# Cross-attention: both head-group pairs of a batch attended in the following batch's trip, with the vector work reordered to match

A Trainium2 kernel in raw Bass, reviewed for correctness before it was run.

## The reference

~~~python
import numpy as np
import jax
import jax.numpy as jnp
def _softmax(x, axis=-1):
    return jax.nn.softmax(x, axis=axis)
def _gelu(x):
    return jax.nn.gelu(x, approximate=True)
def _silu(x):
    return jax.nn.silu(x)
def _sigmoid(x):
    return jax.nn.sigmoid(x)
def _layernorm(x, axis=-1, eps=1e-05):
    m = jnp.mean(x, axis=axis, keepdims=True)
    v = jnp.var(x, axis=axis, keepdims=True)
    return (x - m) / jnp.sqrt(v + eps)
def _scatter_add(tgt, idx, src, axis=0):
    return tgt.at[idx].add(src)
def _segment_sum(src, seg, n):
    return jax.ops.segment_sum(src, seg, n)
kernel_name = 'mk_decoder_postln_d1_seqx_r4_a64233'
def setup_inputs(seed: int=0):
    np.random.seed(seed)
    _w = jnp.asarray
    def _rec_inputs():
        import jax
        import jax.numpy as jnp
        _rk = jax.random.key(seed)
        x = -0.0003929 + 0.9999 * jax.random.normal(jax.random.fold_in(_rk, 1), (32, 112, 512), jnp.float32)
        _lenS = 112 - jax.random.randint(jax.random.fold_in(_rk, 7), (32,), 0, max(1, 112 // 4) + 1, jnp.int32)
        _lenS2 = 375 - jax.random.randint(jax.random.fold_in(_rk, 8), (32,), 0, max(1, 375 // 4) + 1, jnp.int32)
        _ctx_2048P = jax.random.normal(jax.random.fold_in(_rk, 11), (32, 16, 512), jnp.float32)
        _ctx_2048c = jax.random.dirichlet(jax.random.fold_in(_rk, 511), 0.3 * jnp.ones((16,), jnp.float32), (32, 375))
        _ctx_2048t = jnp.einsum('bsk,bkd->bsd', _ctx_2048c, _ctx_2048P)
        _ctx_2048t = _ctx_2048t * jax.lax.rsqrt(jnp.mean(jnp.square(_ctx_2048t)) + 1e-12) * 0.953939
        ctx_2048 = -0.000514642 + 1.00011 * (_ctx_2048t + 0.3 * jax.random.normal(jax.random.fold_in(_rk, 611), (32, 375, 512), jnp.float32))
        _validS = jnp.arange(112)[None, :] < _lenS[:, None]
        _validS2 = jnp.arange(375)[None, :] < _lenS2[:, None]
        _causal = jnp.tril(jnp.ones((112, 112), dtype=bool))
        mask_BxS2_ik0 = jnp.where(jnp.broadcast_to(_validS2[:, :], (32, 375)), 0, 1).astype(jnp.int32)
        return (x, ctx_2048, mask_BxS2_ik0)
    x, ctx_2048, mask_BxS2_ik0 = _rec_inputs()
    def _L0_attn_setup():
        import jax, jax.numpy as jnp
        import numpy as np
        HIDDEN = 512
        KEY = 512
        EPS = 1e-05
        key = jax.random.key(seed)
        k1, k2, k3 = jax.random.split(key, 3)
        B, S = (4, 512)
        x = jax.random.normal(k1, (B, S, HIDDEN), dtype=jnp.float32)
        bq = 1.0 / np.sqrt(HIDDEN)
        qkv = jax.random.uniform(k2, (HIDDEN, KEY * 3), minval=-bq, maxval=bq, dtype=jnp.float32)
        bo = 1.0 / np.sqrt(KEY)
        o_proj = jax.random.uniform(k3, (KEY, HIDDEN), minval=-bo, maxval=bo, dtype=jnp.float32)
        gamma = jnp.ones((HIDDEN,), dtype=jnp.float32)
        beta = jnp.zeros((HIDDEN,), dtype=jnp.float32)
        return {'x': x, 'qkv': qkv, 'o_proj': o_proj, 'gamma': gamma, 'beta': beta}
    _L0_attn_all = _L0_attn_setup()
    _L0_attn_in = {k: v for k, v in _L0_attn_all.items() if k in ('qkv', 'o_proj', 'gamma', 'beta')}
    del _L0_attn_all
    def _L0_xattn_setup():
        import jax, jax.numpy as jnp
        import numpy as np
        import math
        H = 512
        NH = 16
        HD = H // NH
        EPS_LN = 1e-05
        RES_SCALE_MAX = 0.3
        def _nan_clean(x, lim=10000.0):
            return jnp.nan_to_num(x, nan=0.0, posinf=lim, neginf=-lim)
        key = jax.random.key(seed)
        ks = jax.random.split(key, 12)
        B, S, T = (4, 512, 64)
        std = 1.0 / math.sqrt(H)
        return {'hidden_states': jax.random.normal(ks[0], (B, S, H), jnp.float32), 'audio_tokens': jax.random.normal(ks[1], (B, T, H), jnp.float32), 'attention_mask': jax.random.randint(ks[2], (B, T), 0, 2, jnp.int32), 'Wq': jax.random.normal(ks[3], (H, H), jnp.float32) * std, 'bq': jnp.zeros((H,), jnp.float32), 'Wk': jax.random.normal(ks[4], (H, H), jnp.float32) * std, 'bk': jnp.zeros((H,), jnp.float32), 'Wv': jax.random.normal(ks[5], (H, H), jnp.float32) * std, 'bv': jnp.zeros((H,), jnp.float32), 'Wo': jax.random.normal(ks[6], (H, H), jnp.float32) * std, 'bo': jnp.zeros((H,), jnp.float32), 'ln_gamma': jnp.ones((H,), jnp.float32), 'ln_beta': jnp.zeros((H,), jnp.float32), 'residual_scale': jnp.float32(0.05)}
    _L0_xattn_all = _L0_xattn_setup()
    _L0_xattn_in = {k: v for k, v in _L0_xattn_all.items() if k in ('Wq', 'bq', 'Wk', 'bk', 'Wv', 'bv', 'Wo', 'bo', 'ln_gamma', 'ln_beta', 'residual_scale')}
    del _L0_xattn_all
    def _L0_ffn_setup():
        import jax, jax.numpy as jnp
        import numpy as np
        QMAX = 127.0
        EPS = 1e-08
        def _quant_per_tensor(x):
            scale = jnp.maximum(jnp.max(jnp.abs(x)) / QMAX, EPS)
            q = jnp.clip(jnp.round(x / scale), -QMAX, QMAX).astype(jnp.int8)
            return (q, scale)
        def _quant_per_channel(w):
            scale = jnp.maximum(jnp.max(jnp.abs(w), axis=1) / QMAX, EPS)
            q = jnp.clip(jnp.round(w / scale[:, None]), -QMAX, QMAX).astype(jnp.int8)
            return (q, scale)
        def _dyn_quant_linear(x, w, b):
            qx, sx = _quant_per_tensor(x)
            qw, sw = _quant_per_channel(w)
            acc = jnp.matmul(qx.astype(jnp.int32), qw.T.astype(jnp.int32))
            return acc.astype(jnp.float32) * (sx * sw) + b
        key = jax.random.key(seed)
        k1, k2, k3, k4, k5 = jax.random.split(key, 5)
        B, S, H, I = (4, 512, 512, 2048)
        hidden_state = jax.random.normal(k1, (B, S, H), dtype=jnp.float32)
        w1 = jax.random.normal(k2, (I, H), dtype=jnp.float32) * (1.0 / np.sqrt(H))
        b1 = jax.random.normal(k3, (I,), dtype=jnp.float32) * 0.02
        w2 = jax.random.normal(k4, (H, I), dtype=jnp.float32) * (1.0 / np.sqrt(I))
        b2 = jax.random.normal(k5, (H,), dtype=jnp.float32) * 0.02
        return {'hidden_state': hidden_state, 'w1': w1, 'b1': b1, 'w2': w2, 'b2': b2}
    _L0_ffn_all = _L0_ffn_setup()
    _L0_ffn_in = {k: v for k, v in _L0_ffn_all.items() if k in ('w1', 'b1', 'w2', 'b2')}
    del _L0_ffn_all
    return {'x': x, 'ctx_2048': ctx_2048, 'mask_BxS2_ik0': mask_BxS2_ik0, 'L0_attn_qkv': _L0_attn_in['qkv'], 'L0_attn_o_proj': _L0_attn_in['o_proj'], 'L0_attn_gamma': _L0_attn_in['gamma'], 'L0_attn_beta': _L0_attn_in['beta'], 'L0_xattn_Wq': _L0_xattn_in['Wq'], 'L0_xattn_bq': _L0_xattn_in['bq'], 'L0_xattn_Wk': _L0_xattn_in['Wk'], 'L0_xattn_bk': _L0_xattn_in['bk'], 'L0_xattn_Wv': _L0_xattn_in['Wv'], 'L0_xattn_bv': _L0_xattn_in['bv'], 'L0_xattn_Wo': _L0_xattn_in['Wo'], 'L0_xattn_bo': _L0_xattn_in['bo'], 'L0_xattn_ln_gamma': _L0_xattn_in['ln_gamma'], 'L0_xattn_ln_beta': _L0_xattn_in['ln_beta'], 'L0_xattn_residual_scale': _L0_xattn_in['residual_scale'], 'L0_ffn_w1': _L0_ffn_in['w1'], 'L0_ffn_b1': _L0_ffn_in['b1'], 'L0_ffn_w2': _L0_ffn_in['w2'], 'L0_ffn_b2': _L0_ffn_in['b2']}
def reference(x, ctx_2048, mask_BxS2_ik0, L0_attn_qkv, L0_attn_o_proj, L0_attn_gamma, L0_attn_beta, L0_xattn_Wq, L0_xattn_bq, L0_xattn_Wk, L0_xattn_bk, L0_xattn_Wv, L0_xattn_bv, L0_xattn_Wo, L0_xattn_bo, L0_xattn_ln_gamma, L0_xattn_ln_beta, L0_xattn_residual_scale, L0_ffn_w1, L0_ffn_b1, L0_ffn_w2, L0_ffn_b2):
    import jax
    import jax.numpy as jnp
    def _L0_attn_ref(x, qkv, o_proj, gamma, beta):
        import jax, jax.numpy as jnp
        import numpy as np
        HIDDEN = 512
        KEY = 512
        EPS = 1e-05
        residual = x
        mu = jnp.mean(x, axis=-1, keepdims=True)
        var = jnp.mean((x - mu) ** 2, axis=-1, keepdims=True)
        x_norm = (x - mu) / jnp.sqrt(var + EPS) * gamma + beta
        q = x_norm @ qkv[:, :KEY]
        k = x_norm @ qkv[:, KEY:2 * KEY]
        v = x_norm @ qkv[:, 2 * KEY:]
        scale = 1.0 / jnp.sqrt(jnp.float32(KEY))
        scores = jnp.einsum('bsk,btk->bst', q, k) * scale
        S_len = x.shape[1]
        causal = jnp.tril(jnp.ones((S_len, S_len), dtype=bool))
        scores = jnp.where(causal[None], scores, -jnp.inf)
        attn = jax.nn.softmax(scores, axis=-1)
        out = attn @ v
        out = out @ o_proj
        return out + residual
    def _L0_xattn_ref(hidden_states, audio_tokens, attention_mask, Wq, bq, Wk, bk, Wv, bv, Wo, bo, ln_gamma, ln_beta, residual_scale):
        import jax, jax.numpy as jnp
        import numpy as np
        import math
        H = 512
        NH = 16
        HD = H // NH
        EPS_LN = 1e-05
        RES_SCALE_MAX = 0.3
        def _nan_clean(x, lim=10000.0):
            return jnp.nan_to_num(x, nan=0.0, posinf=lim, neginf=-lim)
        B, S, _ = hidden_states.shape
        T = audio_tokens.shape[1]
        hs = _nan_clean(hidden_states).astype(jnp.float32)
        at = _nan_clean(audio_tokens).astype(jnp.float32)
        def proj(x, W, b, L):
            y = x @ W.T + b
            return y.reshape(B, L, NH, HD).transpose(0, 2, 1, 3)
        q = _nan_clean(proj(hs, Wq, bq, S))
        k = _nan_clean(proj(at, Wk, bk, T))
        v = _nan_clean(proj(at, Wv, bv, T))
        scale = max(math.sqrt(HD), 1e-08)
        scores = jnp.einsum('bhsd,bhtd->bhst', q, k) / scale
        scores = jnp.clip(scores, -50.0, 50.0)
        scores = jnp.nan_to_num(scores, nan=0.0, posinf=50.0, neginf=-50.0)
        attend = (attention_mask.astype(jnp.float32) > 0.5)[:, None, None, :]
        scores = jnp.where(attend, scores, -10000.0)
        scores = jnp.clip(scores, -50.0, 50.0)
        probs = jax.nn.softmax(scores, axis=-1)
        probs = jnp.nan_to_num(probs, nan=0.0, posinf=1.0, neginf=0.0)
        probs = probs / (probs.sum(axis=-1, keepdims=True) + 1e-08)
        ctx = jnp.einsum('bhst,bhtd->bhsd', probs, v)
        ctx = ctx.transpose(0, 2, 1, 3).reshape(B, S, H)
        delta = _nan_clean(ctx @ Wo.T + bo)
        rs = jnp.clip(residual_scale, 0.0, RES_SCALE_MAX)
        delta = rs * delta
        mu = delta.mean(axis=-1, keepdims=True)
        var = jnp.mean((delta - mu) ** 2, axis=-1, keepdims=True)
        delta = (delta - mu) / jnp.sqrt(var + EPS_LN) * ln_gamma + ln_beta
        return delta
    def _L0_ffn_ref(hidden_state, w1, b1, w2, b2):
        import jax, jax.numpy as jnp
        import numpy as np
        QMAX = 127.0
        EPS = 1e-08
        def _quant_per_tensor(x):
            scale = jnp.maximum(jnp.max(jnp.abs(x)) / QMAX, EPS)
            q = jnp.clip(jnp.round(x / scale), -QMAX, QMAX).astype(jnp.int8)
            return (q, scale)
        def _quant_per_channel(w):
            scale = jnp.maximum(jnp.max(jnp.abs(w), axis=1) / QMAX, EPS)
            q = jnp.clip(jnp.round(w / scale[:, None]), -QMAX, QMAX).astype(jnp.int8)
            return (q, scale)
        def _dyn_quant_linear(x, w, b):
            qx, sx = _quant_per_tensor(x)
            qw, sw = _quant_per_channel(w)
            acc = jnp.matmul(qx.astype(jnp.int32), qw.T.astype(jnp.int32))
            return acc.astype(jnp.float32) * (sx * sw) + b
        h = _dyn_quant_linear(hidden_state, w1, b1)
        h = jax.nn.gelu(h, approximate=False)
        return _dyn_quant_linear(h, w2, b2)
    x = _layernorm(x + _L0_attn_ref(x, L0_attn_qkv, L0_attn_o_proj, L0_attn_gamma, L0_attn_beta), axis=-1)
    x = _layernorm(x + _L0_xattn_ref(x, ctx_2048, mask_BxS2_ik0, L0_xattn_Wq, L0_xattn_bq, L0_xattn_Wk, L0_xattn_bk, L0_xattn_Wv, L0_xattn_bv, L0_xattn_Wo, L0_xattn_bo, L0_xattn_ln_gamma, L0_xattn_ln_beta, L0_xattn_residual_scale), axis=-1)
    x = _layernorm(x + _L0_ffn_ref(x, L0_ffn_w1, L0_ffn_b1, L0_ffn_w2, L0_ffn_b2), axis=-1)
    return x
_drawn_inputs = setup_inputs
def setup_inputs(seed=0):
    import zlib
    import numpy as np
    out = dict(_drawn_inputs(seed))
    spreads = {'L0_attn_gamma': (1.0, 0.6),
     'L0_attn_beta': (0.0, 0.267),
     'L0_xattn_bq': (0.0, 0.1),
     'L0_xattn_bk': (0.0, 0.8),
     'L0_xattn_bv': (0.0, 0.1),
     'L0_xattn_bo': (0.0, 0.1),
     'L0_xattn_ln_gamma': (1.0, 0.2),
     'L0_xattn_ln_beta': (0.0, 0.1)}
    factors = {'L0_ffn_b2': 3.508}
    for name, (base, spread) in spreads.items():
        noise = np.random.default_rng([zlib.crc32(name.encode()), seed]).standard_normal(out[name].shape)
        drawn = base * np.exp(spread * noise) if base else spread * noise
        out[name] = jnp.asarray(drawn.astype(out[name].dtype))
    for name, factor in factors.items():
        out[name] = (out[name] * factor).astype(out[name].dtype)
    return out
~~~

## The kernel before

This version passed the check below.

Parts that the change does not touch are left out, as marked.

~~~python
from contextlib import ExitStack
import concourse.bass as bass
from concourse import mybir
F32 = mybir.dt.float32
F32R = mybir.dt.float32r
BF16 = mybir.dt.bfloat16
I32 = mybir.dt.int32
ALU = mybir.AluOpType
ACT = mybir.ActivationFunctionType
AX_X = mybir.AxisListType.X
AX_XY = mybir.AxisListType.XY
B, S, D = 32, 112, 512
T = 375
TP = 376
P = 128
C = D // P
GB = 4
NG = B // GB
GT = GB * S
HD = 32
NJ = P // HD
TC = 3
TW = T // TC
HID = 2048
M = HID // P
EPS = 1e-5
QMAX = 127.0
QEPS = 1e-8
ROUND = 12582912.0
E50 = 5.184705528587072e21
EM50 = 1.9287498479639178e-22
XSCALE = float(HD) ** -0.5
ASCALE = float(D) ** -0.5
RES = 4
UT = 2
PASSES = ((0, 0), (0, 1), (1, 0))
LEFT = {}
# ... lines 38 to 51 left out
class Names:
    def __init__(self, nc, ctx, tag):
        self.nc, self.ctx, self.tag = nc, ctx, tag
    def sb(self, name, shape, dt=F32):
        return self.ctx.enter_context(self.nc.sbuf_tensor(f"{self.tag}_{name}", shape, dt))
    def banks(self, name, n, dt=F32, width=512):
        return [self.ctx.enter_context(self.nc.psum_tensor(f"{self.tag}_{name}{i}", [P, width], dt)) for i in range(n)]
    def sem(self, name):
        if self.tag == "sa":
            LEFT.setdefault("counts", []).append(self.nc.alloc_semaphore(name=f"{self.tag}_{name}"))
            return LEFT["counts"][-1]
        return self.ctx.enter_context(self.nc.semaphore(f"{self.tag}_{name}"))
def row(ap, n=S):
    return ap.rearrange("(a d) -> a d", a=1).broadcast_to([n, ap.shape[0]])
def self_attention(nc, x, wqT, wkT, wvT, wo, gamma, beta, xwq, xbq, w1, w2, xw, ctxT, tokens, wraw, wA, wZ, wQ, w1q, w2q, sw1, sw2, x1_d, q_d):
# ... lines 67 to 72 left out
    with ExitStack() as ctx:
# ... lines 74 to 122 left out
        LAST = NG - 1
# ... lines 124 to 514 left out
        def _(pe):
            def product(out, lhs, rhs, done, late=None):
                order = [(c, k) for c in range(C) for k in range(3)] if late is None else [(c, k) for k in range(3) for c in range(C)]
                for i, (c, k) in enumerate(order):
                    l, r = (PASSES if late is None else ((0, 0), (1, 0), (0, 1)))[k]
                    if late is not None and k == 0:
                        pe.wait_ge(x1hi_ok, late - 3 + c)
                    if late is not None and r == 1 and c == 0:
                        pe.wait_ge(x1lo_ok, late)
                    mm = nc.tensor.matmul(out, lhs(l, c), rhs(r, c), start=i == 0, stop=i == len(order) - 1)
# ... lines 525 to 660 left out
def cross_attention(nc, ctxT, maskT, craw, w, bk, bv, bo, ln_gamma, ln_beta, rscale, x1_d, q_d, x2_d, x2_first, amax):
    later = ExitStack()
    x2_out = [later.enter_context(nc.semaphore(f"left_x2_out{p}")) for p in range(2)]
    LEFT.update(later=later, x2_out=x2_out)
    with ExitStack() as ctx:
        n = Names(nc, ctx, "xa")
        NT = B * S // P
# ... lines 668 to 683 left out
        CR = 2
# ... lines 685 to 690 left out
        bSC = ctx.enter_context(nc.psum_tensor("xa_bSC", [P, NJ, 512], F32))
# ... lines 692 to 707 left out
        NFIRST, NSMALL = 4, 3
        Q3 = 3 * HD
        def last(b):
            return isinstance(b, int) and b == B - 1
        def first(b):
            return isinstance(b, int) and b == 0
        def tile_of(b):
# ... lines 715 to 724 left out
        def pair_bank(b, h):
            return bPV[0] if last(b) and h == 3 else bPV[h // 2]
        def value_columns(h):
            return slice(h % 2 * S, (h % 2 + 1) * S)
# ... lines 729 to 736 left out
        def _(sp):
# ... lines 738 to 742 left out
            def result(t):
                if t is not None:
                    sp.wait_ge(amax_ok, t + 1)
                    sp.dma_start(x2_v[t], x1[t % 2][:]).then_inc(x2_out[t % 2], 16)
# ... lines 747 to 753 left out
            def body(b, par, pair):
                if not (isinstance(b, int) and b >= B - 2):
                    sp.wait_ge(clo_ok, b + 1)
                    sp.dma_start(craw, ctxT[b + 2]).then_inc(c_in, 16)
                if not last(b):
                    wait(sp, sc_done, 3 * b)
                    queries(b + 1, 1 - par)
                t = tile_of(b)
                if t is not None:
                    wait(sp, x2_out[t % 2], 16 * (t // 2))
                    sp.dma_start(x1[t % 2][:], x1_v[t]).then_inc(x1_in[t % 2], 16)
# ... lines 765 to 771 left out
        def _(pool):
# ... lines 773 to 792 left out
            def body(b, par, pair):
                tail = tile_of(b - 1)
                for h in range(C):
                    if not (last(b) and h >= 2):
                        pool.wait_ge(pr_ok, 12 * b + 3 * h + 3)
                        wait(pool, ps_ok, 4 * b + h)
# ... lines 799 to 802 left out
                        nc.gpsimd.tensor_tensor(psum[:, :, value_columns(h)], psum01[:], third(h, 2), ALU.add).then_inc(ps_ok, 1)
                    if h == 0 and tail is not None:
                        x1_beta(tail)
                    if h == 1 and tail is not None:
                        norm(tail)
                if tail is not None and not last(b):
                    norm2(tail)
            every(body)
# ... lines 811 to 815 left out
        def _(act):
# ... lines 817 to 848 left out
            def body(b, par, pair):
# ... lines 850 to 857 left out
                probabilities(b, 2)
                if last(b):
                    attended_high(0)
                    attended_high(1)
# ... lines 862 to 868 left out
            for i, ints, bank in w2_blocks:
                act.wait_ge(w2_turn, i + 1)
                nc.scalar.copy(ints, bank.rearrange("p (m o) -> p m o", m=M2)).then_inc(w2_ok, 1)
        @block.vector
        def _(dve):
            def split_low(b, par):
                dve.wait_ge(chi_ok, b)
                nc.vector.tensor_tensor(cx[par][1], craw, cx[par][0].bitcast(F32), ALU.subtract).then_inc(clo_ok, 1)
            dve.wait_ge(bk_in, 16 * NFIRST)
            nc.vector.tensor_copy(keep[:], mask[:]).then_inc(top_ok, 1)
            dve.wait_ge(top_ok, 1)
            nc.vector.tensor_scalar(keep[:], keep[:], 0.5, E50, ALU.is_gt, ALU.mult).then_inc(top_ok, 1)
            dve.wait_ge(top_ok, 2)
            nc.vector.tensor_scalar(keep[:], keep[:], EM50, None, ALU.max).then_inc(top_ok, 1)
            nc.vector.tensor_scalar(rs[:], rsc[:], 0.0, 0.3, ALU.max, ALU.min).then_inc(top_ok, 1)
            dve.wait_ge(top_ok, 4)
            nc.vector.tensor_tensor(rs2[:], rs[:], rs[:], ALU.mult).then_inc(top_ok, 1)
            dve.wait_ge(top_ok, 5)
            def output_weights(c):
                dve.wait_ge(wo_in, 16)
                nc.vector.tensor_copy(w["o"][0][:, c, :], wraw_o[:, c, :]).then_inc(wo_ok, 1)
                dve.wait_ge(wo_ok, 2 * c + 1)
                nc.vector.tensor_tensor(w["o"][1][:, c, :], wraw_o[:, c, :], w["o"][0][:, c, :].bitcast(F32), ALU.subtract).then_inc(wo_ok, 1)
            def high_part(b, h):
                for lo, size, to in pieces(b):
                    hi = nc.vector.tensor_scalar(cT[0][:, h, to:to + size], at[:, h % 2 * S + lo:h % 2 * S + lo + size], bvt[:, h:h + 1], None, ALU.add)
                hi.then_inc(cthi_ok, 1)
            def low_part(b, h):
                dve.wait_ge(cthi_ok, 4 * b + h + 1)
                for lo, size, to in pieces(b):
                    low = nc.vector.scalar_tensor_tensor(out=cT[1][:, h, to:to + size], in0=at[:, h % 2 * S + lo:h % 2 * S + lo + size],
                                                         scalar=bvt[:, h:h + 1], in1=cT[0][:, h, to:to + size].bitcast(F32),
                                                         op0=ALU.add, op1=ALU.subtract)
                low.then_inc(ctlo_ok, 1)
            def attended(b, p):
                q, bank = 2 * b + p, bPV[p]
                if first(b) and p == 0:
                    dve.wait_ge(q_out, 16 * (NG + 1))
                dve.wait_ge(sum_done, q + 1)
                nc.vector.reciprocal(rinv, bank[:, 2 * S:4 * S]).then_inc(ri_ok, 1)
                dve.wait_ge(ri_ok, q + 1)
                nc.vector.tensor_tensor(at, bank[:, 0:2 * S], rinv, ALU.mult).then_inc(at_ok, 1)
                if p == 0:
                    wait(dve, o_done, ((b + 1) * S - 1) // P - CR + 1)
                dve.wait_ge(at_ok, q + 1)
                for h in (2 * p, 2 * p + 1):
                    if not last(b):
                        high_part(b, h)
                for h in (2 * p, 2 * p + 1):
                    low_part(b, h)
            def attended_one(h):
                q, bank = 2 * (B - 1) + h - 1, pair_bank(B - 1, h)
                dve.wait_ge(sum_done, q + 1)
                nc.vector.reciprocal(rinv[:, value_columns(h)], bank[:, sum_columns(h)]).then_inc(ri_ok, 1)
                dve.wait_ge(ri_ok, q + 1)
                nc.vector.tensor_tensor(at[:, value_columns(h)], bank[:, value_columns(h)], rinv[:, value_columns(h)], ALU.mult).then_inc(at_ok, 1)
                dve.wait_ge(at_ok, q + 1)
                high_part(B - 1, h)
                low_part(B - 1, h)
            def last_norm1():
                t, o = NT - 1, bKV[1][:, 0:D]
                dve.wait_ge(o_done, t + 1)
                nc.vector.bn_stats(st1[:], o).then_inc(st_ok, 1)
                dve.wait_ge(st_ok, t + 1)
                dve.sem_inc(agg_go)
                nc.vector.bn_aggr(mv1[:], st1[:]).then_inc(mv_ok, 1)
                dve.wait_ge(mv_ok, t + 1)
                nc.vector.tensor_scalar(ve[:], mv1[:, 1:2], rs2[:, 0:1], EPS, ALU.mult, ALU.add).then_inc(ve_ok, 1)
                dve.wait_ge(y2_ok, t)
                nc.vector.scalar_tensor_tensor(out=dl, in0=o, scalar=mv1[:, 0:1], in1=gam[:], op0=ALU.subtract,
                                               op1=ALU.mult).then_inc(y_ok, 1)
            def result_sum(t):
                dve.wait_ge(rstd_ok, t + 1)
                nc.vector.tensor_tensor(rr[:], rstd[:], rs[:], ALU.mult).then_inc(rr_ok, 1)
                dve.wait_ge(rr_ok, t + 1)
                dve.wait_ge(y_ok, t + 1)
                dve.wait_ge(x1b_ok, t + 1)
                nc.vector.scalar_tensor_tensor(out=x1[t % 2][:], in0=dl, scalar=rr[:, 0:1], in1=x1[t % 2][:], op0=ALU.mult,
                                               op1=ALU.add).then_inc(y2_ok, 1)
            def result_moments(t, mv, ve2):
                dve.wait_ge(y2_ok, t + 1)
                nc.vector.bn_stats(st[:], x1[t % 2][:]).then_inc(st2_ok, 1)
                dve.wait_ge(st2_ok, t + 1)
                dve.sem_inc(agg_go)
                nc.vector.bn_aggr(mv[:], st[:]).then_inc(mv2_ok, 1)
                dve.wait_ge(mv2_ok, t + 1)
                nc.vector.tensor_scalar(ve2[:], mv[:, 1:2], EPS, None, ALU.add).then_inc(ve2_ok, 1)
            def result_norm(t, mv, rstd2):
                dve.wait_ge(rstd2_ok, t + 1)
                nc.vector.tensor_scalar(x1[t % 2][:], x1[t % 2][:], mv[:, 0:1], rstd2[:, 0:1], ALU.subtract, ALU.mult).then_inc(x2_ok, 1)
            def result_max(t):
                dve.wait_ge(x2_ok, t + 1)
                nc.vector.tensor_reduce(rows[:, t:t + 1], x1[t % 2][:], AX_X, ALU.max,
                                        apply_absolute_value=True).then_inc(amax_ok, 1)
            def tail1(t, mv=mv, st=st):
                if t == 0:
                    dve.wait_ge(small_in, 16 * NSMALL)
                    dve.wait_ge(q_out, 16 * (NG + 1))
                dve.wait_ge(o_done, t + 1)
                nc.vector.tensor_tensor(dl, bKV[1][:, 0:D], bot[:], ALU.add).then_inc(dl_ok, 1)
                dve.wait_ge(dl_ok, t + 1)
                nc.vector.bn_stats(st[:], dl).then_inc(st_ok, 1)
                dve.wait_ge(st_ok, t + 1)
                dve.sem_inc(agg_go)
                nc.vector.bn_aggr(mv[:], st[:]).then_inc(mv_ok, 1)
                dve.wait_ge(mv_ok, t + 1)
                nc.vector.tensor_scalar(ve[:], mv[:, 1:2], rs2[:, 0:1], EPS, ALU.mult, ALU.add).then_inc(ve_ok, 1)
                nc.vector.scalar_tensor_tensor(out=dl, in0=dl, scalar=mv[:, 0:1], in1=gam[:], op0=ALU.subtract,
                                               op1=ALU.mult).then_inc(y_ok, 1)
            def tail2(t):
                dve.wait_ge(rstd_ok, t + 1)
                nc.vector.tensor_tensor(rr[:], rstd[:], rs[:], ALU.mult).then_inc(rr_ok, 1)
                dve.wait_ge(rr_ok, t + 1)
                dve.wait_ge(y_ok, t + 1)
                dve.wait_ge(x1b_ok, t + 1)
                nc.vector.scalar_tensor_tensor(out=x1[t % 2][:], in0=dl, scalar=rr[:, 0:1], in1=x1[t % 2][:], op0=ALU.mult,
                                               op1=ALU.add).then_inc(y2_ok, 1)
                dve.wait_ge(y2_ok, t + 1)
                nc.vector.bn_stats(st[:], x1[t % 2][:]).then_inc(st2_ok, 1)
                dve.wait_ge(st2_ok, t + 1)
                dve.sem_inc(agg_go)
                nc.vector.bn_aggr(mv[:], st[:]).then_inc(mv2_ok, 1)
                dve.wait_ge(mv2_ok, t + 1)
                nc.vector.tensor_scalar(ve2[:], mv[:, 1:2], EPS, None, ALU.add).then_inc(ve2_ok, 1)
            def tail3(t):
                dve.wait_ge(rstd2_ok, t + 1)
                nc.vector.tensor_scalar(x1[t % 2][:], x1[t % 2][:], mv[:, 0:1], rstd2[:, 0:1], ALU.subtract, ALU.mult).then_inc(x2_ok, 1)
                dve.wait_ge(x2_ok, t + 1)
                nc.vector.tensor_reduce(rows[:, t:t + 1], x1[t % 2][:], AX_X, ALU.max,
                                        apply_absolute_value=True).then_inc(amax_ok, 1)
            def row_maxima(column, of):
                nc.vector.tensor_copy(amax[0:Q3, column:column + 1], of[0:Q3])
                nc.vector.tensor_copy(amax[0:P - Q3, column + 1:column + 2], of[Q3:P])
            def limits(b, block):
                for i, (h, t0, size, slot) in enumerate(score_pieces[block]):
                    dve.wait_ge(exp_ok, 6 * b + 2 * block + i + 1)
                    for t in range(t0, t0 + size):
                        nc.vector.tensor_scalar(third(h, t), third(h, t), EM50, keep[:, b * TC + t:b * TC + t + 1], ALU.max, ALU.min).then_inc(pr_ok, 1)
            def body(b, par, pair):
                tail = tile_of(b - 1)
                limits(b, 0)
                if not first(b):
                    attended(b - 1, 1)
                if not last(b):
                    split_low(b + 1, 1 - par)
                limits(b, 1)
                if first(b):
                    output_weights(0)
                    output_weights(1)
                if tail is not None:
                    tail1(tail)
                limits(b, 2)
                if first(b):
                    output_weights(2)
                    output_weights(3)
                attended(b, 0)
                if tail is not None and not last(b):
                    tail2(tail)
                    tail3(tail)
            nc.vector.memset(amax[:], 0.0)
            every(body)
            attended_one(C - 2)
            attended_one(C - 1)
            result_sum(NT - 2)
            last_norm1()
            result_sum(NT - 1)
            result_moments(NT - 2, mv1, ve2)
            result_moments(NT - 1, mv, ve3)
            result_norm(NT - 2, mv1, rstd2)
            result_max(NT - 2)
            dve.wait_ge(amax_ok, NT - 1)
            nc.vector.tensor_reduce(top[:], rows[:, 0:NT - 1], AX_X, ALU.max).then_inc(top_ok, 1)
            dve.wait_ge(top_ok, 6)
            row_maxima(0, top)
            result_norm(NT - 1, mv, rstd3)
            result_max(NT - 1)
            dve.wait_ge(amax_ok, NT)
            row_maxima(2, rows[:, NT - 1:NT])
        @block.tensor
        def _(pe):
            def keys(b, par, m):
                wait(pe, k_ok, 4 * b + m)
                for c in range(C):
                    for k, (l, r) in enumerate(PASSES):
                        mm = nc.tensor.matmul(bKV[0][:, 0:TP], w["k"][l][:, c, m * P:(m + 1) * P], cx[par][r][:, c, :],
                                              start=c == 0 and k == 0, stop=c == C - 1 and k == 2)
                mm.then_inc(k_done, 1)
            def values(b, par, t):
                wait(pe, v_ok, 3 * b + t)
                if t == 0:
                    wait(pe, clo_ok, b)
                    wait(pe, dl_ok, tiles_done(b - 2))
                for c in range(C):
                    for k, (l, r) in enumerate(PASSES):
                        mm = nc.tensor.matmul(bKV[1][0:TW, 0:D], cx[par][l][:, c, t * TW:(t + 1) * TW], w["v"][r][:, c, :],
                                              start=c == 0 and k == 0, stop=c == C - 1 and k == 2)
                mm.then_inc(v_done, 1)
            def output(b, chunks=range(C)):
                t = tile_of(b)
                own = slice(t % CR * P, t % CR * P + P)
                if not last(b):
                    pe.wait_ge(ctlo_ok, 4 * b + 4)
                if t == 0:
                    pe.wait_ge(wo_ok, 2 * C)
                if chunks[0] == 0:
                    wait(pe, dl_ok, t)
                    pe.wait_ge(v_ok, 3 * B if last(b) else 3 * b + 6)
                    if last(b):
                        pe.wait_ge(one_ok, 1)
                        nc.tensor.matmul(bKV[1][:, 0:D], one, bot[0:1, :], start=True, stop=False)
                for c in chunks:
                    if last(b):
                        pe.wait_ge(ctlo_ok, 4 * b + c + 1)
                    for k, (l, r) in enumerate(PASSES):
                        mm = nc.tensor.matmul(bKV[1][:, 0:D], cT[l][:, c, own], w["o"][r][:, c, :],
                                              start=c == 0 and k == 0 and not last(b), stop=c == C - 1 and k == 2)
                if chunks[-1] == C - 1:
                    mm.then_inc(o_done, 1)
            pe.wait_ge(const_ok, 2)
            values(0, 0, 0)
            keys(0, 0, 0)
            values(0, 0, 1)
            keys(0, 0, 1)
            def attend(b, par, h):
                s, bank = 4 * b + h, pair_bank(b, h)
                if h == 0:
                    pe.wait_ge(v_ok, 3 * b + 3)
                pe.wait_ge(pr_ok, 3 * s + 3)
                if h % 2 == 0:
                    wait(pe, at_ok, 2 * b + h // 2 - 1)
                elif last(b) and h == 3:
                    pe.wait_ge(at_ok, 2 * b + 1)
                for t in range(TC):
                    for j in range(NJ):
                        mm = nc.tensor.matmul(bank[j * HD:(j + 1) * HD, value_columns(h)], v[par][:, t, h * P + j * HD:h * P + (j + 1) * HD],
                                              pr[h][:, j, t * S:(t + 1) * S], start=t == 0, stop=t == TC - 1)
                mm.then_inc(pv_done, 1)
            def sums(b, p):
                pe.wait_ge(ps_ok, 4 * b + 2 * p + 2)
                for j in range(NJ):
                    mm = nc.tensor.matmul(bPV[p][j * HD:(j + 1) * HD, 2 * S:4 * S], ones[0:TW, :], psum[:, j, :], start=True, stop=True)
                mm.then_inc(sum_done, 1)
            def sums_one(h):
                for t in range(TC):
                    for j in range(NJ):
                        mm = nc.tensor.matmul(pair_bank(B - 1, h)[j * HD:(j + 1) * HD, sum_columns(h)], ones[0:TW, :], pr[h][:, j, t * S:(t + 1) * S],
                                              start=t == 0, stop=t == TC - 1)
                mm.then_inc(sum_done, 1)
            def scores(b, par, block):
                if block == 0:
                    pe.wait_ge(q_in[par], 8 * (b - par) + 16)
                pe.wait_ge(k_ok, 4 * b + block + 2)
                wait(pe, exp_ok, 6 * b + 2 * block)
                for i in range(TC + 1):
                    h, t = divmod((TC + 1) * block + i, TC)
                    for j in range(NJ):
                        own = slice(j * HD, (j + 1) * HD)
                        mm = nc.tensor.matmul(bSC[0:TW, j, i * S:(i + 1) * S], kf[own, h, t * TW:(t + 1) * TW], qf[par][own, h, :],
                                              start=True, stop=True)
                mm.then_inc(sc_done, 1)
            def attend_pair(b, par, p):
                for h in (2 * p, 2 * p + 1):
                    attend(b, par, h)
                sums(b, p)
            def body(b, par, pair):
                scores(b, par, 0)
                if third_value(b):
                    keys(b, par, 2)
                if not first(b):
                    attend_pair(b - 1, 1 - par, 1)
                if third_value(b) == 0:
                    keys(b, par, 2)
                    values(b, par, 2)
                scores(b, par, 1)
                keys(b, par, 3)
                if third_value(b):
                    values(b, par, 2)
                if tile_of(b - 1) is not None:
                    output(b - 1)
                scores(b, par, 2)
                attend_pair(b, par, 0)
                if not last(b):
                    for t in range(2):
                        keys(b + 1, 1 - par, t)
                        values(b + 1, 1 - par, t)
            every(body)
            attend(B - 1, 1, C - 2)
            sums_one(C - 2)
            output(B - 1, range(0, 2))
            attend(B - 1, 1, C - 1)
            sums_one(C - 1)
            output(B - 1, range(2, C))
            pe.wait_ge(const_ok, 4)
            pe.wait_ge(exp_ok, 6 * B)
            for i, ints, bank in w2_blocks:
                wait(pe, w2_ok, i - NJ + 1)
                for m in range(M2):
                    mm = nc.tensor.transpose(bank[:, m * P:(m + 1) * P], ints[:, m, :], identb[:])
                mm.then_inc(w2_turn, 1)
    LEFT["stays"].close()
def ffn(nc, w1q, w2q, sw1, sw2, b1, b2, x2_d, x2_first, amax, h_d, out):
    with ExitStack() as ctx:
        n = Names(nc, ctx, "ff")
        HALF = RES * GT
        hr = n.sb("hr", [P, M, HALF])
        Q4, M2 = M // 4, M // 2
        hs = n.sb("hs", [P, 2, Q4 * GT])
        TU = UT * P
        NU = B * S // TU
        NUH = HALF // TU
        acc = [w1q[:, p, :].bitcast(F32).rearrange("p (j d) -> p j d", j=UT) for p in range(3)]
        MA = 10
        PIECES = ((0, 1), (1, 2), (2, 4), (4, 8), (8, 12), (12, 16))
        ident, identf, ones = n.sb("ident", [P, P], BF16), n.sb("identf", [P, P]), n.sb("ones", [P, P])
        xt1 = n.sb("xt1", [P, GB, D])
        xt = [x2_first, xt1[0:S]]
        xr = [xt1[:, UT * p:UT * p + UT, :] for p in range(2)]
        xqs = n.sb("xqs", [P, GB * D], BF16)
        xq = xqs[0:S].rearrange("s (b d) -> s b d", b=GB)
        xqT = [n.sb(f"xqT{p}", [P, C, GT], BF16) for p in range(2)]
        hq = n.sb("hq", [P, 2, M, TU], BF16)
        W = Q4 * GT
        hqf = hq[:].rearrange("p u m t -> p (u m t)")
        ring = [hqf[:, 0:2 * W].bitcast(F32), hqf[:, 2 * W:4 * W].bitcast(F32), hs[:, 0, :], hs[:, 1, :]]
        b1t, b2t, s2 = n.sb("b1", [P, M]), n.sb("b2", [P, D]), n.sb("s2", [P, D])
        diag = s2[:].rearrange("p (c q) -> p c q", c=C)
        s1x = n.sb("s1x", [P, M])
        xm = n.sb("xm", [P, 4])
        spread = n.sb("spread", [P, P])
        hm, hx = n.sb("hm", [P, NG * 4 + 2]), n.sb("hx", [P, 4])
        warm = n.sb("warm", [P, 1])
        magic, minus, half = n.sb("magic", [P, 1]), n.sb("minus", [P, 1]), n.sb("half", [P, GB])
        both = xqs[:].bitcast(F32)
        y = [both[:, 0:D], both[:, D:2 * D]]
        st, mv, ve, rstd = n.sb("st", [P, UT, 6]), n.sb("mv", [P, UT, 2]), n.sb("ve", [P, UT]), n.sb("rstd", [P, 3, UT])
        nmean, shift = n.sb("nmean", [P, UT]), n.sb("shift", [P, 3, UT])
        bF = n.banks("bF", 8)
        turn = [bF[4 + k][:].bitcast(BF16) for k in range(C)]
        small_in, b2_in, x_in = n.sem("small_in"), n.sem("b2_in"), [n.sem(f"x_in{p}") for p in range(2)]
        zero_ok, const_ok = n.sem("zero_ok"), n.sem("const_ok")
        xm_ok, xsp_ok, xt_all, xs_ok = n.sem("xm_ok"), n.sem("xsp_ok"), n.sem("xt_all"), n.sem("xs_ok")
        diag_ok, row_done, row_ok = n.sem("diag_ok"), n.sem("row_done"), n.sem("row_ok")
        xra_ok, xr_ok, xq_ok, xt_done, xqT_ok = n.sem("xra_ok"), n.sem("xr_ok"), n.sem("xq_ok"), n.sem("xt_done"), n.sem("xqT_ok")
        xqa_ok, xqTa_ok = n.sem("xqa_ok"), n.sem("xqTa_ok")
        FIRST = ((0, slice(0, D)), (1, slice(0, D)), (2, slice(0, D // 2)))
        OTHER = ((3, slice(0, D)), (2, slice(D // 2, D)))
        h_done, h_ok, hm_ok, h_out = n.sem("h_done"), n.sem("h_ok"), n.sem("hm_ok"), [n.sem(f"h_out{k}") for k in range(4)]
        hsp_ok, ht_all, hall_ok, hsc_ok = n.sem("hsp_ok"), n.sem("ht_all"), n.sem("hall_ok"), n.sem("hsc_ok")
        h_in, hrnd_ok, hq_ok = [n.sem(f"h_in{i}") for i in range(NUH)], n.sem("hrnd_ok"), [n.sem(f"hq_ok{i}") for i in range(2)]
        q_used, x2_in = n.sem("q_used"), [n.sem(f"x2_in{p}") for p in range(2)]
        y_ok, y2_ok, st_ok, mv_ok, ve_ok, rstd_ok, o_ok, o_out = (n.sem("y_ok"), n.sem("y2_ok"), n.sem("st_ok"), n.sem("mv_ok"),
                                                                   n.sem("ve_ok"), n.sem("rstd_ok"), n.sem("o_ok"), [n.sem(f"o_out{p}") for p in range(3)])
        x2b_ok, pow_ok, o_last = n.sem("x2b_ok"), n.sem("pow_ok"), n.sem("o_last")
        block = ctx.enter_context(nc.Block())
        x_v = x2_d.rearrange("(g b) s d -> g s b d", b=GB)
        xr_v = x2_d.rearrange("b s d -> (b s) d").rearrange("(u j p) d -> u p j d", j=UT, p=P)
        out_v = out.rearrange("b s d -> (b s) d").rearrange("(u j p) d -> u p j d", j=UT, p=P)
        h_v = h_d.rearrange("g k p w -> (g k p w)").rearrange("(p m t) -> p m t", p=P, m=M)
        def last(g):
            return isinstance(g, int) and g == NG - 1
        def round_tokens(eng, on, g, par):
            wait(eng, x_in[par], 8 * (g - par) + (16 if par else 0))
            for j in range(GB):
                on.tensor_scalar(xt[par][:, j, :], xt[par][:, j, :], xm[0:S, 3:4], ROUND, ALU.mult, ALU.add).then_inc(xr_ok, 1)
            wait(eng, xt_done, 4 * g)
            for j in range(GB):
                eng.wait_ge(xr_ok, 4 * g + j)
                on.tensor_scalar(xq[:, j, :], xt[par][:, j, :], -ROUND, None, ALU.add).then_inc(xq_ok, 1)
        def hidden_part(u, lo, hi):
            i = u % NUH
            return hr[:, lo:hi, i * TU:(i + 1) * TU]
        def narrowed(eng, u):
            eng.wait_ge(hq_ok[0], u + len(PIECES))
            wait(eng, hq_ok[1], u)
        def groups(eng, body, start, stop):
            for g in range(start, min(start + 2, stop)):
                body(g, g % 2)
            if stop - start > 4:
                with eng.Fori(start // 2 + 1, stop // 2) as g:
                    body(g * 2, 0)
                    body(g * 2 + 1, 1)
            else:
                for g in range(start + 2, stop):
                    body(g, g % 2)
        @block.sync
        def _(sp):
            def load_x(g, par):
                wait(sp, xq_ok, 4 * (g - 1))
                if g == 2:
                    sp.wait_ge(xqa_ok, len(OTHER))
                if g == NG - 1:
                    for p in range(2):
                        sp.wait_ge(LEFT["x2_out"][p], 8 * (B * S // P))
                sp.dma_start(xt[par][:], x_v[g]).then_inc(x_in[par], 16)
            def spill(g, par):
                for k in range(4):
                    sp.wait_ge(h_ok, M * g + Q4 * (k + 1))
                    sp.dma_start(h_v[:, Q4 * k:Q4 * (k + 1), (g - RES) * GT:(g - RES + 1) * GT],
                                 ring[k].rearrange("p (m t) -> p m t", m=Q4)).then_inc(h_out[k], 16)
                    if k == 0 and g + 2 < NG:
                        load_x(g + 2, par)
            load_x(1, 1)
            sp.dma_start(b1t[:], b1).then_inc(small_in, 16)
            sp.dma_start(b2t[:], row(b2, P)).then_inc(b2_in, 16)
            for g in range(2, RES + 2):
                load_x(g, g % 2)
            groups(sp, spill, RES, NG)
            for k in range(4):
                sp.wait_ge(h_out[k], 16 * (NG - RES))
            sp.wait_ge(xq_ok, 4 * NG)
            def results(u):
                sp.wait_ge(o_ok, UT * u + UT)
                sp.dma_start(out_v[u], acc[u % 3]).then_inc(o_out[u % 3], 16)
            def hidden_back(i):
                u, k = divmod(i, 4)
                if k == 0:
                    narrowed(sp, u)
                own = (slice(None), slice(Q4 * k, Q4 * (k + 1)), slice(u * TU, (u + 1) * TU))
                sp.dma_start(hr[own], h_v[own]).then_inc(h_in[u], 16)
            sent = 0
            for u in range(NU):
                wait(sp, y2_ok, UT * (u - 1))
# ... lines 1291 to 1401 left out
        def _(dve):
# ... lines 1403 to 1412 left out
            def absmax(g, par, where):
                for k in range(4):
# ... lines 1415 to 1418 left out
                    src = ring[k]
                    ends = () if where else (2, 3, 4) if last(g) and k == 3 else (Q4,)
                    for i, (lo, hi) in enumerate(zip((0,) + ends, ends)):
                        dve.wait_ge(h_ok, M * g + Q4 * k + hi)
                        nc.vector.tensor_reduce(hm[:, span(4 * g + k + i, 1)], src[:, lo * GT:hi * GT], AX_X,
                                                ALU.max, apply_absolute_value=True).then_inc(hm_ok, 1)
                    if k == 1 and not last(g):
                        tokens(g + 1, 1 - par)
            def tokens(g, par):
# ... lines 1428 to 1504 left out
        def _(pe):
# ... lines 1506 to 1524 left out
            def layer1(g, par):
                early = isinstance(g, int) and g == 0
                if not early:
                    pe.wait_ge(xqT_ok, 4 * g + 4)
                for m in range(M):
# ... lines 1530 to 1534 left out
                    mm.then_inc(h_done, 1)
                    if m == 11 and not last(g):
                        turned(g + 1)
            pe.wait_ge(xsp_ok, 1)
# ... lines 1539 to 1569 left out
def build(nc, a, out):
    x1_d = nc.dram_tensor("x1_scratch", [B, S, D], F32, kind="Internal").ap()
    q_d = nc.dram_tensor("q_scratch", [2, B, P, C, S], F32, kind="Internal").ap()
    x2_d = nc.dram_tensor("x2_scratch", [B, S, D], F32, kind="Internal").ap()
    h_d = nc.dram_tensor("h_scratch", [NG - RES, 4, P, M // 4 * GT], F32, kind="Internal").ap()
    weight = lambda ctx, name: [ctx.enter_context(nc.sbuf_tensor(f"{name}{i}", [P, C, D], F32R)) for i in range(2)]
    with ExitStack() as whole:
        w1q, w2q, sw1, sw2, amax = (whole.enter_context(nc.sbuf_tensor(name, shape, dt)) for name, shape, dt in (
            ("w1q", [P, C, HID], BF16), ("w2q", [P, M, D], BF16), ("sw1", [P, M], F32), ("sw2", [P, C], F32),
            ("amax", [S, B], F32)))
        tokens = whole.enter_context(nc.sbuf_tensor("tokens", [S, GB, D], F32))
        with ExitStack() as attention:
            wA, wZ, wQ = weight(attention, "wA"), weight(attention, "wZ"), weight(attention, "wQ")
            wraw = attention.enter_context(nc.sbuf_tensor("wraw", [P, C, D], F32))
# ... lines 1584 to 1588 left out
def kernel(**inputs):
# ... lines 1590 to 1619 left out
    aps = {k: nc.dram_tensor(f"in_{k}", v.shape, mybir.dt.from_np(v.dtype), kind="ExternalInput").ap() for k, v in arrays.items()}
    out = nc.dram_tensor("out", [B, S, D], F32, kind="ExternalOutput").ap()
# ... lines 1622 to 1625 left out
~~~

## The change

The change delays the first pair's probability-value product by one trip, so that in trip `b` the tensor engine runs all four `attend` calls of batch `b - 1` together, followed by both `sums`. The vector engine evaluates both halves of `attended(b - 1, ...)` at the head of its trip, ahead of `limits(b, 0)`. The tensor engine then no longer has to wait for the clamped probabilities of the current batch before starting the next batch's keys and values. The last batch keeps its old tail order.

~~~diff
--- before.py
+++ after.py
@@ -1005,11 +1005,12 @@
                     for t in range(t0, t0 + size):
                         nc.vector.tensor_scalar(third(h, t), third(h, t), EM50, keep[:, b * TC + t:b * TC + t + 1], ALU.max, ALU.min).then_inc(pr_ok, 1)
             def body(b, par, pair):
                 tail = tile_of(b - 1)
+                if not first(b):
+                    attended(b - 1, 0)
+                    attended(b - 1, 1)
                 limits(b, 0)
-                if not first(b):
-                    attended(b - 1, 1)
                 if not last(b):
                     split_low(b + 1, 1 - par)
                 limits(b, 1)
                 if first(b):
@@ -1020,9 +1021,10 @@
                 limits(b, 2)
                 if first(b):
                     output_weights(2)
                     output_weights(3)
-                attended(b, 0)
+                if last(b):
+                    attended(b, 0)
                 if tail is not None and not last(b):
                     tail2(tail)
                     tail3(tail)
             nc.vector.memset(amax[:], 0.0)
@@ -1125,18 +1127,20 @@
                         own = slice(j * HD, (j + 1) * HD)
                         mm = nc.tensor.matmul(bSC[0:TW, j, i * S:(i + 1) * S], kf[own, h, t * TW:(t + 1) * TW], qf[par][own, h, :],
                                               start=True, stop=True)
                 mm.then_inc(sc_done, 1)
-            def attend_pair(b, par, p):
-                for h in (2 * p, 2 * p + 1):
-                    attend(b, par, h)
-                sums(b, p)
+            def attend_pairs(b, par, pairs):
+                for p in pairs:
+                    attend(b, par, 2 * p)
+                    attend(b, par, 2 * p + 1)
+                for p in pairs:
+                    sums(b, p)
             def body(b, par, pair):
                 scores(b, par, 0)
                 if third_value(b):
                     keys(b, par, 2)
                 if not first(b):
-                    attend_pair(b - 1, 1 - par, 1)
+                    attend_pairs(b - 1, 1 - par, range(2))
                 if third_value(b) == 0:
                     keys(b, par, 2)
                     values(b, par, 2)
                 scores(b, par, 1)
@@ -1145,10 +1149,11 @@
                     values(b, par, 2)
                 if tile_of(b - 1) is not None:
                     output(b - 1)
                 scores(b, par, 2)
-                attend_pair(b, par, 0)
-                if not last(b):
+                if last(b):
+                    attend_pairs(b, par, range(1))
+                else:
                     for t in range(2):
                         keys(b + 1, 1 - par, t)
                         values(b + 1, 1 - par, t)
             every(body)
~~~

## The check

The check is the build for the chip, then a run in the instruction-level simulator with its race detector on. The run must end, and the outputs must be finite and agree with the reference within bounds. The ways it can end:

A. it passes
B. a data race: two accesses to the same memory (SBUF, PSUM or DRAM) that nothing orders, a PSUM bank conflict among them
C. a semaphore race: a wait that different increments can meet, or an increment or clear that is not ordered with a wait and can change what the wait sees
D. deadlock or hang: instructions wait on each other for ever, whether the build finds the cycle, the simulator stops, or the run times out
E. NaN or inf turns up in an output or on the way
F. wrong values: finite, but they differ from the reference by more than the check allows
G. a read of memory that was never written or still holds another tile's data, or an access out of bounds
H. the build refuses the kernel: no space, an operand or instruction that the hardware rules do not allow, or a check of the builder such as low-precision accumulation
I. the chip stops the program with an error

## The review, before the run

**PSUM banks `bPV`.** `attend(b-1, 0)` waits `at_ok >= 2(b-1)-1`, which covers (b-2, 0), the last user of `bPV[0]`. `attend(b-1, 2)` waits `2(b-1)`, which covers (b-2, 1). The vector engine produces both at the head of trip b-1. For the last batch, `attend(31, 0)` needs 61 and q = 60 comes from `attended(30, 0)`. Safe.

**`psum` shared by the pairs.** Both pairs write the same two column halves. `sums(b-1, 0)` waits `ps_ok >= 4(b-1)+2`. The pool must see that sum finish before it writes pair 1, presumably through a `sum_done` wait in the omitted lines. The four attends wait only on `v_ok`, `pr_ok` and the `at_ok` counts of batch b-2, so PE reaches `sums(b-1, 0)` and no cycle forms.

**Norm chain.** `tail3` in vector trip b waits for pool `norm2`. That now waits on `sums(b, 0)` in PE trip b+1, which needs `limits(b, 2)` and `attended(b-1, ...)`. Both precede `tail3` on the vector engine. No deadlock found in the visible code.

**`cT` ring.** `attended(b-1, 0)` needs tiles up to (112b-1)//128 - 2. Those finish by batch b-2, and `output(b-2)` runs in PE trip b-1. `output(b-1)` still waits `ctlo_ok >= 4b`. Safe.

**`v[par]`.** Values of b+1 are computed after `attend(b-1, 3)` on PE, so the copy out after `v_done` is ordered.

**`cx[...][1]`, the low part of the context.** This is the doubtful place. `keys(b+1, 1-par, 0)` reads it in pass `(0, 1)`. `split_low(b+1, 1-par)` writes it in vector trip b and increments `clo_ok`. `keys` waits only on `wait(pe, k_ok, 4 * b + m)`. The `clo_ok` wait sits in `values` for `t == 0`, and the loop calls `keys` before `values`.

Before the change, `attend_pair(b, par, 0)` stood ahead of these keys. `attend(b, 1)` waits `pr_ok >= 12b+6`. `limits(b, 0)` supplies 4 of those increments, so the fifth and sixth come from `limits(b, 1)`, which follows `split_low(b+1)` on the vector engine. That ordered the write before the read.

After the change, PE's waits in trip b before `keys(b+1, ..., 0)` are these:
- `pr_ok` up to 12b, `at_ok` up to 2b-2 and `ps_ok` up to 4b, all for batch b-1;
- `ctlo_ok` 4b, which precedes `split_low`;
- `dl_ok` for an earlier tile;
- `q_in`, loaded after `clo_ok >= b` only;
- `k_ok`, `v_ok` and `exp_ok` from ScalarE.

None of these needs `split_low(b+1)`. An indirect path would need ScalarE to wait on it before copying keys (b, 3), and nothing suggests that. It already happens in trip 0: `keys(1, 1, 0)` follows `scores(0, 0, 2)` with no wait for `clo_ok >= 1`. Later trips are worse, because `split_low` now queues behind two `attended` calls.

**`pr[h]` reuse.** The exps of block 0 overwrite `pr[0]` and part of `pr[1]`. Formerly `attend(b-1, 0..1)` and `sums(b-1, 0)`, with its `ps_ok` wait, preceded `scores(b, 0)`, so `sc_done` alone freed them. Now they follow it. The new order needs explicit `pv_done` and `ps_ok` waits in the omitted ScalarE code, which the change does not touch. `pv_done` is raised by `attend` and no visible block waits on it, so it is probably waited there. `ps_ok` for the pool's reads is less certain.

**Numerics and shapes.** The arithmetic, accumulation flags and access patterns are unchanged. If timing lets PE run ahead, it would read a stale or unwritten low part, but the missing order is reportable even when the write happens to come first.

Least trust: the first `keys(b + 1, 1 - par, t)` after `scores(b, par, 2)`, against `split_low`.

Chances: A 11%, B 74%, C 2%, D 5%, E 2%, F 3%, G 2%, H 1%, I 0%.

Forecast: B

## The result

The version failed with a data race.

~~~text
RaceCondition: Single-core race (core 0)
READ(xa_cx11) without proper synchronization with prior op WRITE(xa_cx11) which is DVE instruction #538, but this READ is only synchronized with DVE instructions through #527.
Prior Instruction I-5998 : DVE TensorTensor wait:S[xa_chi_ok]>=1 out=[dt.float32r@xa_cx11_set:[[1504, 128], [1, 1504]]] in=[dt.float32@wraw_set:[[2048, 128], [512, 4], [1, 376]], dt.float32@xa_cx10_set:[[1504, 128], [1, 1504]]] op=AluOpType.subtract  update:S[xa_clo_ok]++1
Current Instruction I-8392 :  PE Matmult out=[dt.float32@xa_bKV0_set:[[512, 128], [1, 376]]] in=[dt.float32r@xa_cx11_set:[[1504, 128], [1, 376]], dt.float32r@wA0_set:[[2048, 128], [1, 128]]] start_tensor_calc=False stop_tensor_calc=False tile_size=(128, 128) tile_position=(0, 0) 
~~~

## The repair

A later version passed the same check. Against the failing version:

~~~diff
--- before.py
+++ after.py
@@ -1044,18 +1044,20 @@
             row_maxima(0, top)
             result_norm(NT - 1, mv, rstd3)
             result_max(NT - 1)
             dve.wait_ge(amax_ok, NT)
             row_maxima(2, rows[:, NT - 1:NT])
         @block.tensor
         def _(pe):
             def keys(b, par, m):
                 wait(pe, k_ok, 4 * b + m)
+                if m == 0:
+                    wait(pe, clo_ok, b)
                 for c in range(C):
                     for k, (l, r) in enumerate(PASSES):
                         mm = nc.tensor.matmul(bKV[0][:, 0:TP], w["k"][l][:, c, m * P:(m + 1) * P], cx[par][r][:, c, :],
                                               start=c == 0 and k == 0, stop=c == C - 1 and k == 2)
                 mm.then_inc(k_done, 1)
             def values(b, par, t):
                 wait(pe, v_ok, 3 * b + t)
                 if t == 0:
                     wait(pe, clo_ok, b)
~~~

## Why

The race is on `cx[1][1]`, the low part of batch 1's context.

**The write.** The prior instruction waits `S[xa_chi_ok]>=1`, subtracts into `xa_cx11` and increments `xa_clo_ok`. That is `split_low(1, 1)`, whose first line is `dve.wait_ge(chi_ok, b)`. The vector `body(0, 0, ...)` issues it after `limits(0, 0)`.

**The read.** The current instruction is a PE matmul into `xa_bKV0` that reads `xa_cx11` and `wA0` with start and stop both false. It fits `keys` at `c == 0, k == 1`, since `PASSES[1]` is `(0, 1)`: high weights, low context. The first such read of `xa_cx11` is `keys(1, 1, 0)`, at the end of the PE's trip 0.

**Order before the change.** `attend_pair(b, par, 0)` stood between `scores(b, par, 2)` and `keys(b + 1, 1 - par, 0)`. Its second `attend` waits `pr_ok >= 12b + 6`. `limits(b, 0)` gives 4 of batch b's 12 increments. The fifth and sixth come from `limits(b, 1)`, which follows `split_low(b + 1)` on the vector engine. So a wait meant for the probabilities also ordered the low part before its use.

**Order after the change.** For every batch but the last, that call is gone. `keys` itself waits only for `wait(pe, k_ok, 4 * b + m)`. The line `wait(pe, clo_ok, b)` is in `values` at `t == 0`, and the loop calls `keys` before `values`. In trip 0 no `attend` runs at all, so no visible PE wait there reaches the vector program of this block before the read.

The number in the message fits this. Suppose waits are not numbered separately. Going back from #538, the four clamps of `limits(0, 0)` are #537 to #534, the memset of `amax` is #533, and the five top-of-block operations are #532 to #528. #527 is then the last vector instruction before this block. The numbering rule itself is not printed.

**The repair.** Two lines in `keys` remove the fault:

`if m == 0:`
`    wait(pe, clo_ok, b)`

`split_low(1)` makes the first visible `clo_ok` increment and each later batch adds one, so `clo_ok >= b` means batch b's low part is written. Calls with `m` of 1, 2 and 3 follow on the same engine and inherit the order. This is a cure: it places the producer's completion ahead of the first consumer.

It adds no cycle in the visible code. On the vector engine `split_low(b + 1)` follows `limits(b, 0)` and, after trip 0, the two `attended(b - 1, ...)` calls, which depend on PE work issued before these keys; its own `chi_ok` wait is met by code that is not printed. The repaired run passed.

After the repair, the older wait in `values` is redundant wherever `keys(b, par, 0)` came first.

**What has nothing to do with it.** The repair keeps the merged `attend_pairs`, the later `sums` and the early `attended` calls, and it passes. The bank use, the reuse of `psum` and the reuse of `pr` are therefore not at fault. Putting `attended` ahead of `split_low` delays the write in later trips, but in trip 0 no `attended` call comes before `split_low`, and the race is already reported there.

**Not settled.** Whether the matmul really overtook the subtraction in simulated time is not shown. The message states missing order, not a wrong value. In later trips no visible wait orders this read either, but the message reports this one race alone.

## On a chip

Yes, it could do harm on a chip: the Trainium skill's "Trainium Architecture — The Big Picture" says the engines run in parallel and are ordered only by semaphores, so nothing in the visible code would hold the matmul back until `split_low` had finished. The keys could then be built from old or partly written low parts when timing allows it. No chip run is shown, and how often the tensor engine would get ahead is not settled.

## The review in hindsight

The review was right, in letter, buffer and place. The deciding step was asking what the removed `attend_pair(b, par, 0)` had ordered besides its own operands. It counted `pr_ok >= 12b+6` against the 4 increments of `limits(b, 0)` and saw that the fifth and sixth come after `split_low(b+1)`. It then listed the PE waits left before `keys(b+1, ..., 0)` and found none that reaches `split_low(b+1)`; it left out the one-time `wo_ok` wait in `output`, which is met by vector work of trip 0 and does not change the finding. It also named the trip: "It already happens in trip 0: `keys(1, 1, 0)` follows `scores(0, 0, 2)` with no wait for `clo_ok >= 1`", which matches the reported pair.

The second suspicion, that the new order "needs explicit `pv_done` and `ps_ok` waits in the omitted ScalarE code", was rightly left open, since those lines are not printed. The repaired version keeps that order and passes, which closes it.

## What to carry to other kernels

When work moves to another loop trip, list each wait that leaves its old place and work out everything it ordered, including earlier writes by the same producer engine that have nothing to do with the moved work. For each later reader, check that it or something ahead of it on its engine waits on the semaphore of its own input, or on another increment from which that input's completion follows. A wait that sits only in the second of two consumers, as `clo_ok` did in `values`, does not protect the first. Check the first trip separately, since work guarded by `not first(b)` takes its waits away with it.
